# Deferred evacuation of the per-part PSUM sums: the ScalarE copies out of `bank_a` are queued in `add_up` and issued by a new `copy_sums` in the early parts, the drain between phases and the main parts

A Trainium2 kernel in Tile, reviewed for correctness before it was run.

## The reference

~~~python
import numpy as np
import jax
import jax.numpy as jnp
def _softmax(x, axis=-1):
    return jax.nn.softmax(x, axis=axis)
def _gelu(x):
    return jax.nn.gelu(x, approximate=True)
def _silu(x):
    return jax.nn.silu(x)
def _sigmoid(x):
    return jax.nn.sigmoid(x)
def _layernorm(x, axis=-1, eps=1e-05):
    m = jnp.mean(x, axis=axis, keepdims=True)
    v = jnp.var(x, axis=axis, keepdims=True)
    return (x - m) / jnp.sqrt(v + eps)
def _scatter_add(tgt, idx, src, axis=0):
    return tgt.at[idx].add(src)
def _segment_sum(src, seg, n):
    return jax.ops.segment_sum(src, seg, n)
kernel_name = 'mk_gnn_resnorm_d1_gnn_r8_b42399'
def setup_inputs(seed: int=0):
    np.random.seed(seed)
    _w = jnp.asarray
    def _rec_inputs():
        import jax
        import jax.numpy as jnp
        _gk = jax.random.key(seed)
        x = -0.000202 + 1 * jax.random.normal(jax.random.fold_in(_gk, 1), (12500, 128), jnp.float32)
        _s = jax.random.randint(jax.random.fold_in(_gk, 2), (200000,), 0, 12500, jnp.int32)
        _d = jax.random.randint(jax.random.fold_in(_gk, 3), (200000,), 0, 12500, jnp.int32)
        _loop = jnp.arange(12500, dtype=jnp.int32)
        src = jnp.concatenate([_s, _d, _loop])
        dst = jnp.concatenate([_d, _s, _loop])
        _o = jnp.argsort(dst, stable=True)
        src = src[_o]
        dst = dst[_o]
        return (x, src, dst)
    x, src, dst = _rec_inputs()
    def _L0_gnn_setup():
        import jax, jax.numpy as jnp
        import numpy as np
        N_NODES = 6250
        N_EDGES = 100000
        IN_FEAT = 128
        OUT_FEAT = 128
        key = jax.random.key(seed)
        ks = jax.random.split(key, 9)
        s = 1.0 / np.sqrt(IN_FEAT)
        return {'x': jax.random.normal(ks[0], (N_NODES, IN_FEAT), dtype=jnp.float32), 'src': jax.random.randint(ks[1], (N_EDGES,), 0, N_NODES), 'dst': jax.random.randint(ks[2], (N_EDGES,), 0, N_NODES), 'W1': jax.random.uniform(ks[3], (IN_FEAT, OUT_FEAT), jnp.float32, -s, s), 'b1': jax.random.uniform(ks[4], (OUT_FEAT,), jnp.float32, -s, s), 'W2': jax.random.uniform(ks[5], (OUT_FEAT, 1), jnp.float32, -s, s), 'b2': jax.random.uniform(ks[6], (1,), jnp.float32, -s, s), 'W4': jax.random.uniform(ks[7], (IN_FEAT, OUT_FEAT), jnp.float32, -s, s), 'b4': jax.random.uniform(ks[8], (OUT_FEAT,), jnp.float32, -s, s)}
    _L0_gnn_all = _L0_gnn_setup()
    _L0_gnn_in = {k: v for k, v in _L0_gnn_all.items() if k in ('W1', 'b1', 'W2', 'b2', 'W4', 'b4')}
    del _L0_gnn_all
    return {'x': x, 'src': src, 'dst': dst, 'L0_gnn_W1': _L0_gnn_in['W1'], 'L0_gnn_b1': _L0_gnn_in['b1'], 'L0_gnn_W2': _L0_gnn_in['W2'], 'L0_gnn_b2': _L0_gnn_in['b2'], 'L0_gnn_W4': _L0_gnn_in['W4'], 'L0_gnn_b4': _L0_gnn_in['b4']}
def reference(x, src, dst, L0_gnn_W1, L0_gnn_b1, L0_gnn_W2, L0_gnn_b2, L0_gnn_W4, L0_gnn_b4):
    import jax
    import jax.numpy as jnp
    def _L0_gnn_ref(x, src, dst, W1, b1, W2, b2, W4, b4):
        import jax, jax.numpy as jnp
        import numpy as np
        N_NODES = 6250
        N_EDGES = 100000
        IN_FEAT = 128
        OUT_FEAT = 128
        n_nodes = x.shape[0]
        theta = x[dst] - x[src]
        w = jax.nn.sigmoid(jax.nn.relu(theta @ W1 + b1) @ W2 + b2)
        w_theta = w * theta
        agg = jax.ops.segment_sum(w_theta, dst, num_segments=n_nodes)
        indeg = jax.ops.segment_sum(jnp.ones((dst.shape[0], 1), x.dtype), dst, num_segments=n_nodes)
        return agg + indeg * (x @ W4 + b4)
    x = _layernorm(x + _L0_gnn_ref(x, src, dst, L0_gnn_W1, L0_gnn_b1, L0_gnn_W2, L0_gnn_b2, L0_gnn_W4, L0_gnn_b4), axis=-1)
    return x
_drawn_inputs = setup_inputs
def setup_inputs(seed=0):
    import zlib
    import numpy as np
    out = dict(_drawn_inputs(seed))
    spreads = {}
    factors = {'L0_gnn_b1': 26.638}
    for name, (base, spread) in spreads.items():
        noise = np.random.default_rng([zlib.crc32(name.encode()), seed]).standard_normal(out[name].shape)
        drawn = base * np.exp(spread * noise) if base else spread * noise
        out[name] = jnp.asarray(drawn.astype(out[name].dtype))
    for name, factor in factors.items():
        out[name] = (out[name] * factor).astype(out[name].dtype)
    return out
~~~

## The kernel before

This version passed the check below.

Parts that the change does not touch are left out, as marked.

~~~python
from contextlib import ExitStack, contextmanager
import concourse.bass as bass
import concourse.tile as tile
from concourse import mybir
from concourse.bass import IndirectOffsetOnAxis, ds
from concourse.masks import make_identity
from concourse._compat import with_exitstack
F32 = mybir.dt.float32
BF16 = mybir.dt.bfloat16
F16 = mybir.dt.float16
I32 = mybir.dt.int32
U16 = mybir.dt.uint16
AF = mybir.ActivationFunctionType
OP = mybir.AluOpType
AX = mybir.AxisListType
SP = mybir.EngineType.SP
IN_ORDER = {mybir.EngineType.PE, mybir.EngineType.DVE, mybir.EngineType.Activation}
P = 128
D = 128
K = 8
J = K // 2
KV = 4
BE = K * P
SUB = 2
SW = 56
HALF = 64
AW = 130
ZW = 2 * AW
G = 4
TC = 8
TG = 7
NZ = 6
NW = 4
AHEAD = 4
LEAD = 3
LB = 5
NH = 8
NX = NH // 2
FIRST = P // K
MORE = 10
PLAIN = FIRST + MORE
HS = 16
HR = 40
HT = 2
HB = 8
HX = HB + SUB
RG = 4
HK = HR * HS
HQ = HK // P
HOT = P * HT
LEADS = (0, 1, 2, 2, 3, 4, 5, 6, 6, 7)
NU = 4
BP = J * P
RW = BP + HK
NO = 3
NY = 3
W0 = 4
LISTS = 2
S2 = P // LISTS
CE = 1656
HL = CE // LISTS
WL = HL + 1
BL = BE // LISTS
BPL = BL // 2
HE = HS // LISTS
HKL = HR * HE
BIG = 1 << 14
AREA = 1 << 14
TOP = (1 << 23) + 63 * AREA
MOVES = 9
LOW = 9
UNIT = 2.0 ** -23
REL = HOT << LOW
NOT = P
EPS = 1e-5
# ... lines 76 to 89 left out
):
    nc = tc.nc
    N = x.shape[0]
    E = src.shape[0]
    E1 = PLAIN * BE
    NS = PLAIN - (E1 - E) // CE
    NF = PLAIN + (E - E1) // CE
    TAIL = E - E1 - (NF - PLAIN) * CE
    NK = NS // SUB
    JT = -(-TAIL // (2 * P))
# ... lines 100 to 104 left out
    n0 = len(chunks) * P * TC
    while n0 < N:
        t = max(1, (N - n0) // P)
        p_ = min(P, (N - n0) // t)
        chunks.append((n0, p_, t))
        n0 += p_ * t
    const = ctx.enter_context(tc.tile_pool(name="const", bufs=1))
    dram = ctx.enter_context(tc.tile_pool(name="dram", bufs=1, space=bass.MemoryType.DRAM))
    z = dram.tile([N, 2 * D], F32, name="z")
    u_d = dram.tile([N, D], F32, name="u_d")
    ep = ctx.enter_context(tc.tile_pool(name="edges", bufs=1))
    pp = ctx.enter_context(tc.tile_pool(name="placed", bufs=2))
    sets = [(s0, min(S2, NS - s0), min(S2, NF - s0)) for s0 in range(PLAIN, NS, S2)]
    placed = {0: (const.tile([P, K, PLAIN], I32, name="src0"),
                  const.tile([P, K, PLAIN], BF16, name="rel0"), None)}
# ... lines 120 to 127 left out
    def load(i):
        s0, n, full = sets[i]
        es = ep.tile([P, WL], I32, name="es")
        ed = ep.tile([P, WL], I32, name="ed")
        dp = ep.tile([P, 1], I32, name="dp")
# ... lines 133 to 150 left out
    of_buf = const.tile([P, HT * RG * HB * HS], F32, name="of")
    tabs = const.tile([P, HR, HT, D], F32, name="tabs")
# ... lines 153 to 171 left out
    wts = const.tile([P, 2, D], F32, name="wts")
# ... lines 173 to 177 left out
    wni = const.tile([P, 2, D], F32, name="wni")
# ... lines 179 to 182 left out
    for name, v in (("w2_r", W2), ("b4_r", b4)):
        rows[name] = const.tile([P, D], F32, name=name)
# ... lines 185 to 187 left out
    b2_c = const.tile([P, 1], F32, name="b2_c")
# ... lines 189 to 192 left out
    ident_b = const.tile([P, P], BF16, name="ident_b")
    iota_row = const.tile([P, P], F32, name="iota_row")
    nc.gpsimd.iota(iota_row, pattern=[[1, P]], base=0, channel_multiplier=0,
                   allow_small_or_imprecise_dtypes=True)
    iota_p = const.tile([P, 1], F32, name="iota_p")
    nc.gpsimd.iota(iota_p, pattern=[[0, 1]], base=0, channel_multiplier=1,
                   allow_small_or_imprecise_dtypes=True)
    lag = const.tile([P, HALF], F32, name="lag")
# ... lines 201 to 215 left out
    places = const.tile([P, 1 << LOW], I32, name="places")
    nc.gpsimd.iota(places, pattern=[[1, 1 << LOW]], base=0, channel_multiplier=0)
    nc.vector.tensor_scalar(places, places, 1 << 29, None, op0=OP.bitwise_or)
    eps_c = const.tile([P, 1], F32, name="eps_c")
    nc.vector.memset(eps_c, EPS)
    ones_r = const.tile([1, P], F32, name="ones_r")
    nc.vector.memset(ones_r, 1.0)
    cps = ctx.enter_context(tc.tile_pool(name="ps_c", bufs=1, space=bass.MemoryType.PSUM))
    fix = cps.tile([P, 512], F32, name="fix")
# ... lines 225 to 228 left out
    own_f = const.tile([P, D], F32, name="own_f")
    gate = fix[:, 2 * P - 2 * K:2 * P].rearrange("p (i k) -> p i k", k=K)
    w2_f = w2_r.rearrange("p (o m) -> p o m", o=1)
    oh_all = const.tile([P, NO * RW], F32, name="oh")
    assert NO * BE <= NO * RW
    at_first = const.tile([P, PLAIN // SUB], F32, name="at_first")
    y2_buf = [const.tile([P, D], F32, name=f"y2{i}") for i in range(2 * NY)]
# ... lines 236 to 239 left out
    away = const.tile([P, 1], F32, name="away")
    mine = const.tile([P, 1], F32, name="mine")
    def constants():
        nc.vector.tensor_copy(ident_b, ident)
        nc.vector.tensor_scalar_mul(wneg, wts[:, 0, :], -1.0)
        nc.scalar.activation(fix[:, :HALF], iota_row[:, :HALF], AF.Copy)
        nc.scalar.activation(w2_b, w2_r, AF.Copy)
        half = const.tile([P, 1], F32, name="half")
        nc.vector.tensor_scalar(half, iota_p, float(HALF), -float(HALF), op0=OP.is_ge, op1=OP.mult)
# ... lines 249 to 254 left out
        nodes = const.tile([P, HT], F32, name="nodes")
        node_c = const.tile([P, 1], F32, name="node_c")
        nc.vector.tensor_scalar(node_c, iota_p, float(HT), None, op0=OP.mult)
        nc.vector.tensor_scalar(nodes, iota_row[:, :HT], node_c, -1.0, op0=OP.add, op1=OP.mult)
        most = const.tile([P, 1], F32, name="most")
        nc.vector.memset(most, float(SW + HKL))
        return nodes, most
    xw_buf = [const.tile([P, D], F32, name=f"xw{i}") for i in range(5)]
    u_buf = [const.tile([P, D], F32, name=f"u{i}") for i in range(3)]
    for t in xw_buf + u_buf:
        nc.vector.memset(t, 0.0)
    wxh_buf = [const.tile([P, HQ, AW], F32, name=f"wxh{i}") for i in range(3)]
# ... lines 267 to 269 left out
    xT_all = const.tile([P, HX, HK], F32, name="xT")
# ... lines 271 to 277 left out
    hot_src = const.tile([P, NU, RG * HB * HS], F16, name="hot_src")
    hots = {}
    zbuf = [const.tile([P, K, ZW], F32, name=f"zbuf{i}") for i in range(NZ)]
# ... lines 281 to 295 left out
    stage = [t[:, :, :2 * D] for t in zbuf[NX:]]
    stage.append(xT_flat[:, HX * HK - 2 * BE:].rearrange("p (k d) -> p k d", k=K))
    assert late_at + NS <= HX * HK - 2 * BE
    for i in range(NX, NZ):
# ... lines 300 to 302 left out
    def gather(s, eighth=None, behind=None):
# ... lines 304 to 307 left out
        for k in ks:
            if gathers:
                rest = nc.gpsimd.engine_nop()
                tc.add_manual_dep(
                    rest.ins, gathers[-1].ins.name,
                    mybir.DependencyInfo(mybir.DependencyClass.NoSync, mybir.DependencyReason.DATA),
                    reason="between two gathers")
                gathers.append(rest)
            ins = nc.gpsimd.indirect_dma_start(
                out=rows_of(s)[:, k, :], out_offset=None, in_=z if s >= NH else x,
# ... lines 318 to 320 left out
            if s < NH and 0 <= at < len(table_steps):
                waits.append((table_steps[at], mybir.DependencyClass.Sync))
            if behind is not None:
                waits.append((behind, mybir.DependencyClass.Sync))
            for other, kind in waits:
                tc.add_manual_dep(
                    ins.ins, other.ins.name,
                    mybir.DependencyInfo(kind, mybir.DependencyReason.DATA), reason="gathers' pace")
            gathers.append(ins)
    base_f = early(NS)[0:1, :]
    first_c = xT_flat[:, late_at:late_at + NS]
    first_b = const.tile([1, NS], I32, name="first_b")
    step_c = const.tile([P, NK], F32, name="step_c")
    nc.vector.memset(step_c[:, 0:1], 0.0)
    NB = 12
    bad = const.tile([P, 8 + NB * len(sets)], F32, name="bad")
    nc.vector.memset(bad, 0.0)
    def bases(c0, c1, ps):
# ... lines 339 to 342 left out
        pb = ps.tile([P, P * G], F32, name="pxa")[:, :c1 - c0]
# ... lines 344 to 371 left out
    def first_turned(t, ps):
        n = t.shape[0]
        f = turn_f[:n]
        nc.scalar.activation(f, t, AF.Copy)
        pt = ps.tile([P, P * G], F32, name="pxa")[:, :n]
        nc.tensor.transpose(pt, f, ident[:n, :n])
        return pt.rearrange("p (s k) -> p k s", k=K)
    def place_first_src(s0, m, ps, t):
        return nc.scalar.activation(placed[0][0][:, :, s0:s0 + m], first_turned(t, ps), AF.Copy)
    def place_first_dst(s0, m, ps, t):
        pt = first_turned(t, ps)
# ... lines 383 to 386 left out
        nc.vector.tensor_tensor(o, pt, spread_k(first_c), op=OP.subtract)
        nc.scalar.activation(placed[0][1][:, :, s0:s0 + m], o, AF.Copy)
        check(o, SW)
    def place(i, scratch, es, ed, dp):
# ... lines 391 to 395 left out
        c = ep.tile([P, 24], F32, name="col")
# ... lines 397 to 406 left out
        t = ep.tile([P, WL], F32, name="et")
        nc.scalar.activation(t[:, :HL], ed[:, :HL], AF.Identity, scale=float(BIG), bias=c[:, 0:1])
        left = ep.tile([P, WL], F32, name="ew")
# ... lines 410 to 414 left out
        C = -(-HL // 2)
        for j in range(2):
            at = slice(j * C, min(j * C + C, HL))
            m = at.stop - at.start
            step = ep.tile([P, C], F32, name="st")[:, :m]
            v.tensor_sub(step, ed[:, at.start + 1:at.stop + 1], ed[:, at])
            q = ep.tile([P, P * G], F32, name="eq")[:, :m]
# ... lines 422 to 432 left out
        key = ep.tile([P, WL], F32, name="ed")
# ... lines 434 to 445 left out
        was = ep.tile([P, WL], F32, name="es")
        v.tensor_scalar(was.bitcast(I32), turn, (HR - 1) << 23, None, op0=OP.bitwise_xor)
        yield "k"
        tops = ep.tile([P, WL], F32, name="ed")[:, :HKL].rearrange("p (r e) -> p r e", e=HE)
# ... lines 450 to 460 left out
        free = ep.tile([P, WL], F32, name="ew")
# ... lines 462 to 465 left out
        hd = ep.tile([P, P * G], F32, name="eq").bitcast(BF16)
# ... lines 467 to 478 left out
        hrel = pp.tile([P, S2, HQ], BF16, name="hrel")
        for q0 in range(0, HQ, G):
# ... lines 481 to 486 left out
            for at in (slice(h * S2, (h + 1) * S2) for h in range(LISTS)):
                nc.scalar.activation(hrel[at, :, q0:q0 + n_q].rearrange("p j q -> p q j"), pt[at, :, at],
                                     AF.Copy)
        hot_s = dram.tile([HR // RG, S2, LISTS, RG * HE], F16, name=f"hot_s{i}")
        rows_d = dram.tile([S2, RW], BF16, name=f"off_d{i}")
# ... lines 492 to 499 left out
        w = ep.tile([P, WL], I32, name="ed")
        NC = 4
        C = -(-WL // NC)
        assert 3 * C <= WL - HKL // 2 and 2 * HKL <= WL - HKL // 2
        for j in range(NC):
            at = slice(j * C, min(j * C + C, WL))
            m = at.stop - at.start
            pw = ep.tile([P, 2 * C + 1], F32, name="sc")
# ... lines 508 to 542 left out
        for r in range(MOVES):
            m = 1 << r
            u = ep.tile([P, WL], I32, name="ew" if r % 2 else "et")
            bit = ep.tile([P, WL], I32, name="ed" if r else "ew")
# ... lines 547 to 551 left out
        to = ep.tile([P, WL], I32, name="ed")[:, :BL]
# ... lines 553 to 555 left out
        off = ep.tile([P, P * G], F32, name="eq").bitcast(BF16)[:, :BPL]
# ... lines 557 to 560 left out
        t = ep.tile([P, WL], F32, name="ew")
        nc.scalar.activation(t[:, :BPL], to[:, :, 0], AF.Identity, bias=c[:, 1:2])
        v.tensor_scalar(t[:, BPL:BL], to[:, :, 1], float(NOT), None, op0=OP.is_ge)
        src_i = pp.tile([P, K, S2], I32, name="src_i")
        rel = pp.tile([P, K, S2], BF16, name="rel")
        low = ep.tile([P, WL], I32, name="es")[:, :BL]
        v.tensor_scalar(low, w[:, :BL], BIG - 1, None, op0=OP.bitwise_and)
        f = low.bitcast(F32)
        nc.scalar.activation(f, low, AF.Copy)
        ends = f.rearrange("p (e h) -> p h e", h=2)
        for e, to in ((ends, src_i), (t[:, :BL].rearrange("p (h e) -> p h e", h=2), rel)):
# ... lines 572 to 577 left out
            for h in range(2):
                nc.scalar.activation(
                    to[:, h], pt[:, h].rearrange("p k (l s) -> p l k s", l=LISTS), AF.Copy)
        placed[s0] = src_i, rel, rows_d
    with tc.manual_schedule(engines={SP}), tc.tile_pool(name="work", bufs=2) as wp, tc.tile_pool(
        name="ps_y", bufs=2, space=bass.MemoryType.PSUM
    ) as ps_y, tc.tile_pool(
        name="ps_l", bufs=1, space=bass.MemoryType.PSUM
    ) as ps_l:
        parts, blocks = {}, {}
        batch = []
        ready = []
        xTs = []
        def next_xT():
            xTs.append(xT_buf[len(xTs) % len(xT_buf)])
            return xTs[-1]
        turn_y = [0]
        def y_tile():
# ... lines 596 to 598 left out
            return ps_y.tile([P, G, D], F32, name="y")
        def bank(name="pxa"):
            return ps_l.tile([P, P * G], F32, name=name)
# ... lines 602 to 607 left out
        def table_chunk(c, xt):
# ... lines 609 to 611 left out
            for g0 in range(0, m, G):
# ... lines 613 to 615 left out
                for j in range(g):
                    pe = nc.tensor.transpose(px[:, j, :np_], xt[:np_, g0 + j, :], ident[:np_, :np_])
                table_steps.append(pe)
                xT = next_xT()
                nc.scalar.activation(xT[:, :g, :np_], px[:, :g, :np_], AF.Copy)
                py = y_tile()[:np_, :g]
                pu = ps_l.tile([P, G, D], F32, name="pd")[:np_, :g]
# ... lines 623 to 629 left out
                for j in range(g):
                    pe = nc.tensor.matmul(pu[:, j, :], xT[:, j, :np_], wts[:, 1, :],
                                          start=False, stop=j == g - 1)
                table_steps.append(pe)
                nc.scalar.activation(zt[:np_, at, :D], py, AF.Copy)
                nc.scalar.activation(us[:np_, at, :], pu, AF.Copy)
            act = nc.scalar.activation(zt[:np_, :m, D:], xt[:np_, :m, :], AF.Copy)
            for to, t in ((z, zt), (u_d, us)):
                nc.sync.dma_start(
# ... lines 639 to 646 left out
        def load_block(b):
            xw = xw_buf[b % len(xw_buf)]
            blocks[b] = {"first": [], "xw": xw}
            y2 = blocks[b]["y2"] = y2_buf[b % NY]
            y2b = blocks[b]["y2b"] = y2_buf[NY + b % NY] if b * SUB >= PLAIN else y2
            x2 = blocks[b]["x2"] = y2 if b >= W0 else x2_buf[b]
            for h in range(SUB):
                first = nc.values_load(
                    first_b[0:1, b * SUB + h:b * SUB + h + 1], engines=[SP], min_val=0, max_val=N - SW,
                    skip_runtime_bounds_check_because="first_b is at most N - SW")
                blocks[b]["first"].append(first)
                nc.sync.dma_start(xw[h * HALF:h * HALF + SW, :], x[ds(first, SW), :])
                rows = z[ds(first, SW), :D] if b >= W0 else x[ds(first, SW), :]
                to = y2b if h and b * SUB >= PLAIN else x2
                nc.sync.dma_start(to[h * HALF:h * HALF + SW, :], rows)
            if b * SUB >= PLAIN:
                (_, _, rows_d), i = set_of(b * SUB)
                to_all = wp.tile([P, RW], BF16, name="to_all")
                for h in range(SUB):
                    nc.sync.dma_start(
                        to_all[h * HALF:(h + 1) * HALF, :],
                        rows_d[i + h:i + h + 1, :].to_broadcast([HALF, RW]))
                blocks[b]["to_all"] = to_all
        def load_u(b):
            u = blocks[b]["u"] = u_buf[b % len(u_buf)]
            for h, first in enumerate(blocks[b]["first"]):
                nc.sync.dma_start(u[h * HALF:h * HALF + SW, :], u_d[ds(first, SW), :])
        xwT = early(P)
        def window(b):
            d = blocks[b]
            pw = bank()
            nc.tensor.transpose(pw[:, :P], d["x2"], ident)
            nc.scalar.activation(xwT, pw[:, :P], AF.Copy)
            pw = bank()
            nc.tensor.matmul(pw[:, :D], xwT, wts[:, 0, :], start=True, stop=True)
            for h in range(SUB):
                at = slice(h * HALF, h * HALF + SW)
                nc.scalar.activation(d["y2"][at], pw[at, :D], AF.Copy)
        def plain_oh(b):
            return oh_all[:, b % NO * BE:(b % NO + 1) * BE]
# ... lines 687 to 693 left out
        def place_one_hots():
            turned = const.tile([P, 1], F32, name="turned")
# ... lines 696 to 700 left out
        def one_hot(s, halves=(0, 1)):
# ... lines 702 to 714 left out
            if 0 in halves:
                newest_act[0] = nc.scalar.activation(
                    oh, blocks[b]["to_all"], AF.Abs, scale=mine, bias=away)
            if 1 in halves:
                newest_act[0] = nc.scalar.activation(oh, oh, AF.Relu, scale=-1.0, bias=1.0)
                for i in range(SUB):
                    parts[s + i] = {"oh": oh[i * HALF:(i + 1) * HALF]}
        def y_of(s):
            b, h = divmod(s, SUB)
            return blocks[b]["y2b" if h else "y2"][h * HALF:(h + 1) * HALF, :]
        def spread_y(s):
            d = parts[s]
            d["y"] = []
            for k0 in range(0, K, J):
                y = y_tile() if s < PLAIN - 1 else ps_y.tile([P, G, D], F32, name="y")
                d["y"].append(y)
                if s < NH:
                    px = bank().rearrange("p (k e) -> p k e", e=P)
                    for j in range(J):
                        nc.tensor.transpose(px[:, j, :], rows_of(s)[:, k0 + j, :], ident)
                    xT = next_xT()
                    nc.scalar.activation(xT, px[:, :J, :], AF.Copy)
                    for j in range(J):
                        nc.tensor.matmul(y[:, j, :], xT[:, j, :], wneg, start=j == 0, stop=False,
# ... lines 739 to 743 left out
        def one_hot_w(s):
            (_, rel, _), i = set_of(s)
            parts[s]["ow"] = []
            for k0 in range(0, K if s < PLAIN else J, J):
                ow = wp.tile([P, J, HALF], F32, name="ow", bufs=6)
                nc.vector.tensor_tensor(
                    ow, iota_f.to_broadcast([P, J, HALF]),
                    rel[:, k0:k0 + J, i:i + 1].to_broadcast([P, J, HALF]), op=OP.is_equal)
                parts[s]["ow"].append(ow)
        asks = [0]
        def ask(s, behind):
# ... lines 755 to 758 left out
        def logits(s):
            zs = rows_of(s)
            lg = parts[s]["lg"] = wp.tile([P, K, 1], F32, name="lg")
# ... lines 762 to 783 left out
        def gate_sums(s):
# ... lines 785 to 788 left out
            if s >= PLAIN:
                (_, rel, _), i = set_of(s)
                nc.scalar.activation(wx[:, J:, D + 1:], rel[:, J:, i:i + 1], AF.Copy)
        def scale_rows(s, tiles):
            wx = own_of(s)
            for i, k in enumerate(tiles):
                last = nc.scalar.activation(wx[:, k, :D], wx[:, k, :D], AF.Copy, scale=wx[:, k, D:D + 1])
                if i % 2:
                    ask(s, last)
# ... lines 798 to 812 left out
        for g, lead in enumerate(LEADS):
            for at in range(PLAIN - lead, NS, HB):
                fetches.append((max(at, PLAIN), g, min(at + HB, NS)))
        fetches.sort()
        fetches = [(*f, i) for i, f in enumerate(fetches)]
        EP = RG * HS
        def hot_load(f):
            i0, g, i1, i = f
            a = i0
            while a < i1:
                (hot_s, _, n), j = hot_set(a)
                m = min(i1 - a, n - j)
# ... lines 825 to 836 left out
        def hot_products(f):
# ... lines 838 to 841 left out
            pd = ps_l.tile([P, G, P], F32, name="pd").rearrange("p g e -> p (g e)")[:, :w]
# ... lines 843 to 848 left out
        def hot_out(f, pd):
# ... lines 850 to 853 left out
            a = i0
            while a < i1:
                j = (a - PLAIN) % HX
                m = min(i1 - a, HX - j)
                nc.scalar.activation(to[:, j:j + m, q, :, x:x + RG * HE], pd[:, a - i0:a - i0 + m], AF.Copy)
                a += m
        def tables():
# ... lines 861 to 868 left out
        def products_ahead(s, t):
            if t < NS:
                y = ps_y.tile([P, G, D], F32, name="y")
# ... lines 872 to 901 left out
        def hot_logits(s):
            lg = wp.tile([P, HQ, 1], F32, name="lgh")
            for q in range(HQ):
                h = wp.tile([P, D], F32, name="hh", bufs=1)
# ... lines 906 to 909 left out
        def hot_weights(s):
            wx = parts[s]["wxh"]
            for q in range(HQ):
                last = nc.scalar.activation(wx[:, q, :D], hot_x(s, q), AF.Copy, scale=wx[:, q, D:D + 1])
            ask(s, last)
            (_, hrel, _), j = hot_set(s)
            owh = parts[s]["owh"] = wp.tile([P, HQ, HALF], F32, name="owh", bufs=3)
# ... lines 917 to 919 left out
        def shift(b):
            sh = blocks[b]["sh"] = wp.tile([P, HALF], F32, name="sh")
# ... lines 922 to 926 left out
        bank_a = ps_l.tile([P, P * G], F32, name="pa")
        def sums_of(s):
            b, h = divmod(s, SUB)
            return bank_a[h * HALF:(h + 1) * HALF, b % 2 * AW:b % 2 * AW + AW]
        def rows_in(s):
            h = s % SUB
            return slice(h * HALF, (h + 1) * HALF)
# ... lines 934 to 938 left out
        def last_terms_of(s):
            d = parts.pop(s)
            terms = []
            if s < PLAIN:
                terms += [(d["ow"][1][:, k, :], own_of(s)[:, J + k, :]) for k in range(J)]
            else:
                terms += [(d["owh"][:, q, :], d["wxh"][:, q, :]) for q in range(HQ)]
            if s:
                at = rows_in(s - 1)
                terms.append((blocks[s // SUB]["sh"][at], blocks[(s - 1) // SUB]["a"][at]))
            return terms
        def add_up(s, t):
            both = []
            if s is not None:
                terms = terms_of(s)
                both.append([(sums_of(s), *x, i == 0, False) for i, x in enumerate(terms)])
            if t is not None:
                terms = last_terms_of(t)
                both.append([(sums_of(t), *x, False, i == len(terms) - 1) for i, x in enumerate(terms)])
            for i in range(max(len(x) for x in both)):
                for x in both:
                    if i < len(x):
                        to, one, w, first, last = x[i]
                        newest[0] = nc.tensor.matmul(to, one, w, start=first, stop=last)
            if t is not None:
                b, h = divmod(t, SUB)
                if h == 0:
                    blocks[b]["a"] = wp.tile([P, AW], F32, name="a", bufs=3)
                nc.scalar.activation(blocks[b]["a"][rows_in(t)], sums_of(t), AF.Copy)
        def own(b):
            d = blocks[b]
            a = d["a"]
            plain = b * SUB < PLAIN
            sw = wp.tile([P, 2], F32, name="sw")
            nc.scalar.activation(sw, a[:, D:], AF.Copy, bias=1.0)
            newest_act[0] = nc.scalar.activation(own_f, d["xw"], AF.Copy, scale=sw[:, 0:1])
            d["deg"] = a[:, D + 1:] if plain else sw[:, 1:]
        rooted = []
        minus = const.tile([P, LB], F32, name="minus")
        nc.vector.memset(minus, -0.5)
        def root():
            for sd, mv, of in rooted:
                m = len(of)
                ready.extend((first, vb, mv[:, j, 0:1], sd[:, j:j + 1])
                             for j, (first, vb) in enumerate(of))
            rooted.clear()
        def normalize(b):
            root()
            d = blocks[b]
            mine = own_f
            nc.vector.tensor_sub(mine, mine, d["a"][:, :D])
            if not batch:
                batch.append((wp.tile([P, LB, 2], F32, name="mv"), []))
            mv, of = batch[0]
            i = len(of)
            v = wp.tile([P, D], F32, name="v", bufs=LB + 1)
            nc.vector.scalar_tensor_tensor(
                v, d["u"], d["deg"], mine, op0=OP.mult, op1=OP.add)
            st = wp.tile([P, nc.vector.BN_STATS_DIM], F32, name="st")
            nc.vector.bn_stats(st, v)
            nc.vector.bn_aggr(mv[:, i, :], st)
            of.append((d["first"], v))
            left = NK - 1 - b
            if len(of) == LB or left < 3:
                m = len(of)
                sd = wp.tile([P, LB], F32, name="sd")
                for p in (
# ... lines 1006 to 1008 left out
                    tc.add_manual_dep(
                        p.ins, gathers[-1].ins.name,
                        mybir.DependencyInfo(mybir.DependencyClass.NoSync, mybir.DependencyReason.DATA),
                        reason="between two gathers")
                    gathers.append(p)
                rooted.append((sd, mv, of))
                batch.clear()
            if left < 3:
                root()
            for _ in range(min(1 if left >= 12 else 3, len(ready))):
                first, vb, mean, rstd = ready.pop(0)
                o = wp.tile([P, D], F32, name="o", bufs=2)
                nc.vector.tensor_scalar(o, vb, mean, rstd, op0=OP.subtract, op1=OP.mult)
# ... lines 1022 to 1028 left out
        def chunk():
            c = len(done)
            xts.extend(table_load(i) for i in range(len(xts), min(c + 3, len(chunks))))
            done.append(table_chunk(c, xts[c]))
        first = place_first_src(0, FIRST, ps_l, src_f)
        gathered = [0]
        def gather_first():
            while gathered[0] < AHEAD and (gathered[0] + 1) * len(chunks) <= (len(done) + 1) * NH:
                gather(gathered[0])
                gathered[0] += 1
# ... lines 1039 to 1053 left out
        def advance(kinds, n=1):
            for _ in range(n):
# ... lines 1056 to 1058 left out
                if steps[1] is None:
                    steps[0] = None
        while len(done) < len(chunks):
            chunk()
            gather_first()
# ... lines 1064 to 1084 left out
        def spend(kinds, most=NS):
            while most and credit[0] > 0 and steps[0] is not None and steps[1] in kinds:
                credit[0] -= cost[steps[1]]
                advance(kinds)
                most -= 1
        def early_part(s):
            b, h = divmod(s, SUB)
            if s == NH:
                tables()
            credit[0] = min(credit[0] + 8.0, 8.0) if s < PLAIN - 5 else 400.0
            spend("kc" if s < NH else "kcbsnmp")
            if s == PLAIN - 4:
                credit[0] = 400.0
                spend("kcbsnmzp")
                assert steps[0] is None
                credit[0] = 0.0
            now = 2 * (s - (PLAIN - 9))
            due = fetches[now:now + 2] if 0 <= now < len(LEADS) else []
            for f in due + [f for f in rest_of if max(f[0] - 5, PLAIN - 3) == s]:
                hot_load(f)
            if h == 0:
                fetch(b + 2)
                if b + 1 < W0:
                    window(b + 1)
                if b:
                    load_u(b - 1)
            if h == 1:
                load_dst((s + 3) // SUB)
            asks[0] = 0
            if s + AHEAD < NH:
                gather(s + AHEAD)
            if s:
                add_up(s - 1, s - 2 if s > 1 else None)
            one_hot_w(s)
            logits(s)
            if s + 1 < PLAIN:
                spread_y(s + 1)
            else:
                products_ahead(NS, PLAIN)
                products_ahead(PLAIN, PLAIN + 1)
            gate_sums(s)
            weigh(s)
            if s + 2 < PLAIN and h == 0:
                one_hot(s + 2)
            if h == 0:
                shift(b)
            if h and b:
                own(b - 1)
            if h == 0 and b > 1:
                normalize(b - 2)
            for f in due:
                hot_tiles(f)
                hot_out(f, hot_products(f))
            if tiled:
                f = tiled.pop()
                opened.append((f, hot_products(f)))
            if opened:
                hot_out(*opened.pop())
            now = due_at(s, 3)
            for f in now[:-1]:
                hot_tiles(f)
                hot_out(f, hot_products(f))
            for f in now[-1:]:
                hot_tiles(f)
                if s == PLAIN - 1:
                    opened.append((f, hot_products(f)))
                else:
                    tiled.append(f)
            if s + 2 >= PLAIN:
                one_hot(PLAIN + 2 * h)
        for s in range(PLAIN):
            early_part(s)
        load_u(PLAIN // SUB - 1)
        normalize(PLAIN // SUB - 2)
        add_up(PLAIN - 1, PLAIN - 2)
        add_up(None, PLAIN - 1)
        own(PLAIN // SUB - 1)
        normalize(PLAIN // SUB - 1)
        def part(s):
            b, h = divmod(s, SUB)
            asks[0] = 0
            credit[0] = min(credit[0] + (3.3 if s < PLAIN + S2 else 2.85), 6.0)
            if s in turns:
                edges[s + 3] = turns[s], load(turns[s])
            if s in edges:
                i, loaded = edges.pop(s)
                assert steps[0] is None
                steps[:] = place(i, lambda: bank("last"), *loaded), "k"
            for f in rest_of:
                if f[0] - 5 == s:
                    hot_load(f)
            if h == 0:
                fetch(b + 2)
                if b - 1 in blocks and "u" not in blocks[b - 1]:
                    load_u(b - 1)
            ended = h == 1 and PLAIN // SUB <= b - 1 < NK
            closed = h == 0 and PLAIN // SUB <= b - 2 < NK
            if opened:
                hot_out(*opened.pop())
            now = due_at(s, 3)
            if now:
                hot_tiles(now[0])
            if s < NS:
                logits(s)
            if PLAIN <= s - 1 < NS:
                add_up(s - 1, s - 2 if s - 2 >= PLAIN else None)
            if s == NS:
                add_up(None, NS - 1)
            if now:
                opened.append((now[0], hot_products(now[0])))
            if s < NS:
                open_gate(s)
                gate_sums(s)
            if s < NS:
                weigh_rest(s, 0)
                hot_logits(s)
                weigh(s)
                hot_weights(s)
                one_hot_w(s)
                if now[1:]:
                    hot_out(*opened.pop())
                    hot_tiles(now[1])
                weigh_rest(s, 1)
                advance("p")
                products_ahead(s + 1, s + 2)
                if now[1:]:
                    opened.append((now[1], hot_products(now[1])))
            if ended and s < NS:
                own(b - 1)
            if h == 0 and s + 4 < NS:
                one_hot(s + 4, (0,))
            if h == 0 and s < NS:
                shift(b)
            if h == 1 and s + 3 < NS:
                one_hot(s + 3, (1,))
            if closed:
                normalize(b - 2)
            if s == NS:
                own(NK - 1)
                normalize(NK - 1)
            ask(s, newest_act[0])
            spend("kcbsnmz")
        with tc.manual_schedule(engines=IN_ORDER):
            for s in range(PLAIN, NS + 1):
                part(s)
    bad_i = const.tile([P, 1], I32, name="bad_i")
    with tc.tile_pool(name="post_ps", bufs=1, space=bass.MemoryType.PSUM) as pps:
        one = const.tile([P, 1], F32, name="one")
        nc.vector.tensor_reduce(one, bad, AX.X, OP.max)
        pb = pps.tile([P, P], F32, name="pb2")
        nc.tensor.transpose(pb, one.to_broadcast([P, P]), ident)
        nc.vector.tensor_reduce(one, pb, AX.X, OP.max)
        nc.vector.tensor_scalar(bad_i, one, 0.0, None, op0=OP.is_gt)
    flag = nc.values_load(bad_i[0:1, 0:1], min_val=0, max_val=1)
    with tc.If(flag > 0):
        any_dst(tc, x, out, src, dst, wneg, wts, b1, W2, b2_c, b4, b4_r, ident, iota_row, iota_p, eps_c)
def any_dst(tc, x, out, src, dst, wneg, wts, b1, W2, b2_c, b4, b4_r, ident, iota_row, iota_p, eps_c):
    nc = tc.nc
    N = x.shape[0]
    E = src.shape[0]
    NT = -(-N // P)
    NF = N // P
    NR = (NT + 1) * P
    groups = [(t, min(TG, NF - t), P) for t in range(0, NF, TG)]
    if N % P:
        groups.append((NF, 1, N % P))
    with tc.tile_pool(name="g_dram", bufs=1, space=bass.MemoryType.DRAM) as dram:
        z = dram.tile([NR, 2 * D], F32, name="z")
        acc = dram.tile([NR, AW], F32, name="acc")
        with tc.tile_pool(name="g_pre", bufs=1) as ep:
            ZW = 3 * AW
            zero = ep.tile([P, ZW], F32, name="zero")
# ... lines 1257 to 1264 left out
        with tc.tile_pool(name="g_tab", bufs=2) as tp, tc.tile_pool(
            name="g_tab_ps", bufs=2, space=bass.MemoryType.PSUM
        ) as tps:
            for t0, nt, n in groups:
                xs = tp.tile([P, TG, D], F32, name="gx")
# ... lines 1270 to 1274 left out
                ny = tp.tile([P, TG, D], F32, name="gny")
                for j in range(nt):
                    px = tps.tile([P, P], F32, name="gpx")
                    nc.tensor.transpose(px[:, :n], xs[:n, j, :], ident[:n, :n])
                    xT = tp.tile([P, P], F32, name="gxT")
                    nc.scalar.activation(xT[:, :n], px[:, :n], AF.Copy)
                    py = tps.tile([P, D], F32, name="gpy")
                    nc.tensor.matmul(py[:n], xT[:, :n], wneg, start=True, stop=True)
                    nc.scalar.activation(ny[:n, j, :], py[:n], AF.Copy)
                nc.sync.dma_start(rows[:, :, :D], ny[:n, :nt, :])
        with tc.tile_pool(name="gen1", bufs=1) as g1, tc.tile_pool(
            name="gen", bufs=2
        ) as gp, tc.tile_pool(name="gen_ps", bufs=2, space=bass.MemoryType.PSUM) as gps:
            lower = g1.tile([P, P], F32, name="lower")
            nc.vector.tensor_scalar(lower, iota_row, iota_p, None, op0=OP.is_lt)
            spare = g1.tile([P, 1], F32, name="spare")
            nc.vector.tensor_scalar(spare, iota_p, float(N), None, op0=OP.add)
            b1_r = g1.tile([P, D], F32, name="b1_r")
            w2_r = g1.tile([P, D], F32, name="w2_r")
# ... lines 1294 to 1296 left out
            def block(e0, n_k, n_p):
                n_e = n_k * n_p
                si = gp.tile([P, K], I32, name="gsi")
                di = gp.tile([P, K], I32, name="gdi")
# ... lines 1301 to 1304 left out
                df = gp.tile([P, K], F32, name="gdf")
                nc.vector.tensor_copy(df[:n_p, :n_k], di[:n_p, :n_k])
                for k, n in enumerate([n_p] * n_k):
                    zs = gp.tile([P, 2 * D], F32, name="gzs")
                    zd = gp.tile([P, 2 * D], F32, name="gzd")
# ... lines 1310 to 1313 left out
                    h = gp.tile([P, D], F32, name="gh")
                    nc.vector.tensor_sub(h[:n], zs[:n, :D], zd[:n, :D])
                    nc.vector.tensor_add(h[:n], h[:n], b1_r[:n])
                    hs = gp.tile([P, D], F32, name="ghs")
                    lg = gp.tile([P, 1], F32, name="glg")
                    nc.vector.scalar_tensor_tensor(
                        hs[:n], h[:n], 0.0, w2_r[:n], op0=OP.max, op1=OP.mult, accum_out=lg[:n])
                    m = gp.tile([P, AW], F32, name="gm")
# ... lines 1322 to 1325 left out
                    pd = gps.tile([P, P], F32, name="gpd")
                    nc.tensor.transpose(pd[:, :n], df[:n, k:k + 1].to_broadcast([n, P]),
                                        ident[:n, :n])
                    same = gp.tile([P, P], F32, name="gsame")
                    nc.vector.tensor_scalar(same[:n, :n], pd[:n, :n], df[:n, k:k + 1], None,
                                            op0=OP.is_equal)
                    pm = gps.tile([P, AW], F32, name="gpm")
                    nc.tensor.matmul(pm[:n], same[:n, :n], m[:n], start=True, stop=True)
                    a = gp.tile([P, AW], F32, name="ga")
                    nc.scalar.activation(a[:n], pm[:n], AF.Copy)
                    e = gp.tile([P, P], F32, name="ge")
                    c = gp.tile([P, 4], F32, name="gc")
# ... lines 1338 to 1343 left out
                    to = gp.tile([P, 1], I32, name="gto")
# ... lines 1345 to 1355 left out
        with tc.tile_pool(name="g_fin", bufs=2) as fp, tc.tile_pool(
            name="g_fin_ps", bufs=2, space=bass.MemoryType.PSUM
        ) as fps:
            for t0, nt, n in groups:
                for j in range(nt):
                    r0 = (t0 + j) * P
                    a = fp.tile([P, AW], F32, name="fa")
                    nc.sync.dma_start(a[:n], acc[r0:r0 + n, :])
                    xs = fp.tile([P, D], F32, name="fx")
                    nc.sync.dma_start(xs[:n], x[r0:r0 + n, :])
                    px = fps.tile([P, P], F32, name="fpx")
                    nc.tensor.transpose(px[:, :n], xs[:n], ident[:n, :n])
                    xT = fp.tile([P, P], F32, name="fxT")
                    nc.scalar.activation(xT[:, :n], px[:, :n], AF.Copy)
                    py = fps.tile([P, D], F32, name="fpy")
                    nc.tensor.matmul(py[:n], xT[:, :n], wts[:, 1, :], start=True, stop=True)
                    u = fp.tile([P, D], F32, name="fu")
                    nc.vector.tensor_add(u[:n], py[:n], b4_r[:n])
                    sw = fp.tile([P, 1], F32, name="fsw")
                    nc.vector.tensor_scalar(sw[:n], a[:n, D:D + 1], 1.0, None, op0=OP.add)
                    v = fp.tile([P, D], F32, name="fv")
# ... lines 1377 to 1380 left out
                    st = fp.tile([P, nc.vector.BN_STATS_DIM], F32, name="fst")
                    nc.vector.bn_stats(st[:n], v[:n])
                    mv = fp.tile([P, 2], F32, name="fmv")
                    nc.vector.bn_aggr(mv[:n], st[:n])
                    sd = fp.tile([P, 1], F32, name="fsd")
                    nc.scalar.activation(sd[:n], mv[:n, 1:2], AF.Sqrt, bias=eps_c[:n])
                    nc.vector.reciprocal(sd[:n], sd[:n])
                    o = fp.tile([P, D], F32, name="fo")
# ... lines 1389 to 1391 left out
_INS = ['x', 'src', 'dst', 'L0_gnn_W1', 'L0_gnn_b1', 'L0_gnn_W2', 'L0_gnn_b2', 'L0_gnn_W4', 'L0_gnn_b4']
def kernel(**inputs):
# ... lines 1394 to 1398 left out
    for name in _INS:
        a = _np.ascontiguousarray(inputs[name])
        arrays[f"in_{name}_dram"] = a
        args.append(nc.dram_tensor(f"in_{name}_dram", a.shape, mybir.dt.from_np(a.dtype), kind="ExternalInput").ap())
    shape = tuple(inputs['x'].shape)
    args.append(nc.dram_tensor("out_0_dram", shape, F32, kind="ExternalOutput").ap())
# ... lines 1405 to 1409 left out
~~~

## The change

`add_up` used to issue the ScalarE copy of a finished part's sums as soon as its last matmul was traced. Because ScalarE runs in program order in the main phase, that copy held up the gate and row-scaling work behind it while TensorE finished. The copy is now recorded in `summed` and issued by `copy_sums()`. In the main phase this happens after `weigh_rest(s, 1)`, so ScalarE can do independent work first; the early phase keeps its old order by calling it right after `add_up`.

~~~diff
--- before.py
+++ after.py
@@ -963,9 +963,14 @@
             if t is not None:
                 b, h = divmod(t, SUB)
                 if h == 0:
                     blocks[b]["a"] = wp.tile([P, AW], F32, name="a", bufs=3)
-                nc.scalar.activation(blocks[b]["a"][rows_in(t)], sums_of(t), AF.Copy)
+                summed.append(t)
+        summed = []
+        def copy_sums():
+            while summed:
+                t = summed.pop(0)
+                nc.scalar.activation(blocks[t // SUB]["a"][rows_in(t)], sums_of(t), AF.Copy)
         def own(b):
             d = blocks[b]
             a = d["a"]
             plain = b * SUB < PLAIN
@@ -1114,8 +1119,9 @@
             if s + AHEAD < NH:
                 gather(s + AHEAD)
             if s:
                 add_up(s - 1, s - 2 if s > 1 else None)
+                copy_sums()
             one_hot_w(s)
             logits(s)
             if s + 1 < PLAIN:
                 spread_y(s + 1)
@@ -1156,9 +1162,11 @@
             early_part(s)
         load_u(PLAIN // SUB - 1)
         normalize(PLAIN // SUB - 2)
         add_up(PLAIN - 1, PLAIN - 2)
+        copy_sums()
         add_up(None, PLAIN - 1)
+        copy_sums()
         own(PLAIN // SUB - 1)
         normalize(PLAIN // SUB - 1)
         def part(s):
             b, h = divmod(s, SUB)
@@ -1204,12 +1212,14 @@
                 if now[1:]:
                     hot_out(*opened.pop())
                     hot_tiles(now[1])
                 weigh_rest(s, 1)
+                copy_sums()
                 advance("p")
                 products_ahead(s + 1, s + 2)
                 if now[1:]:
                     opened.append((now[1], hot_products(now[1])))
+            copy_sums()
             if ended and s < NS:
                 own(b - 1)
             if h == 0 and s + 4 < NS:
                 one_hot(s + 4, (0,))
~~~

## The check

The check is the build for the chip, then a run in the instruction-level simulator with its race detector on. The run must end, and the outputs must be finite and agree with the reference within bounds. The ways it can end:

A. it passes
B. a data race: two accesses to the same memory (SBUF, PSUM or DRAM) that nothing orders, a PSUM bank conflict among them
C. a semaphore race: a wait that different increments can meet, or an increment or clear that is not ordered with a wait and can change what the wait sees
D. deadlock or hang: instructions wait on each other for ever, whether the build finds the cycle, the simulator stops, or the run times out
E. NaN or inf turns up in an output or on the way
F. wrong values: finite, but they differ from the reference by more than the check allows
G. a read of memory that was never written or still holds another tile's data, or an access out of bounds
H. the build refuses the kernel: no space, an operand or instruction that the hardware rules do not allow, or a check of the builder such as low-precision accumulation
I. the chip stops the program with an error

## The review, before the run

The arithmetic of the copy is unchanged. What moves is its place in the trace, and Tile derives dependencies from trace order. So every reader of `blocks[..]["a"]` and every later writer of `bank_a` must be checked against the new position.

**Readers of `a`.** There are three. `last_terms_of(s)` reads `blocks[(s - 1) // SUB]["a"][at]` as a matmul operand. `own(b)` and `normalize(b)` read the whole block.

**Sizes.** E = 412500, PLAIN = 26, E1 = 26624, CE = 1656. The floor of -385876 / 1656 is -234, so NS = 260 and NK = 130. The last part is 259 (b = 129, h = 1), and 258 is h = 0 of the same block.

**Early parts.** `copy_sums()` directly follows `add_up(s - 1, ...)`, so the order is the old one. Safe.

**Drain between the phases.** `add_up(PLAIN - 1, PLAIN - 2)`, `copy_sums()`, `add_up(None, PLAIN - 1)`, `copy_sums()`. The second call needs `a` of part 24, and it has been copied. Safe.

**Main parts, s < NS.** `add_up(s - 1, s - 2)` finishes part s-2 and reads `a` of part s-3. That copy was traced in `part(s - 1)`. At s = 28 the reader wants part 25, copied in the drain. `own(b - 1)` at h = 1 needs parts s-3 and s-2, and `copy_sums()` precedes it. Safe.

**Last trip, s = NS = 260.** This is the least trustworthy place. Two calls run back to back:
- `add_up(s - 1, ...)` is `add_up(259, 258)`. Since 258 has h = 0, it creates a new `blocks[129]["a"]` and only appends 258 to `summed`.
- `if s == NS: add_up(None, NS - 1)` then calls `last_terms_of(259)`. Its final term is `blocks[129]["sh"][0:64]` with `blocks[129]["a"][0:64]`.

Before the change the copy of 258 stood between the two. Now `summed` is [258, 259], and the first `copy_sums()` reached is the one after the `if s < NS` block. The carry matmul for part 259 is therefore traced before any write to that tile.

No read-after-write edge can exist, because the writer comes later; the later copy would instead be ordered behind the read. Tag `a` has `bufs=3`, so this block rotates onto the slot that block 126 used. The bytes belong to an earlier tile, and the simulator refuses such a read. If it were allowed, part 259 would receive block 126's sums as carry. If Tile cannot place a tile that is read before its first write, the failure would instead surface at build.

**PSUM `bank_a`.** Parts s and s-2 share 64 partitions and use different columns (`b % 2 * AW`). The Trainium skill's PSUM page says a starting matmul clears written-bits over bank and quadrants but leaves data. A pending copy of s-2 therefore still sees its sums. That copy is also traced before the next `add_up`, and Tile serializes the ScalarE copy and the later TensorE matmuls, which use one bank of the one tile `bank_a`. On the last trip 258 and 259 are in different halves. Safe.

**Slots of `a`.** Block b is first written in `part(2b + 2)`. Block b-3 was last read by `normalize(b - 3)` in `part(2b - 2)`. No slot deadlock in steady state.

**In-order engines.** For s < NS the deferred copy precedes `advance("p")` and `products_ahead`, and nothing before it on TensorE or VectorE in that part needs the rows of `a` that it fills. No cycle.

**Closure.** `summed = []` is assigned after `add_up` is defined but before any call. Fine.

**Semaphores.** None are written by hand. DMA pacing through `newest_act` is untouched, because this copy never updated it.

Chances: A 3, B 3, C 1, D 12, E 4, F 7, G 63, H 6, I 1.

Forecast: G.

## The result

The version read memory that it had not written, or went out of bounds.

~~~text
RuntimeError: Attempt to read data for sbuf tensor a_37421 (id: 3366) accessed memory that's potentially conflicting with
  - a_36850 (line 966, id: 3288)
~~~

## The repair

A later version passed the same check. Against the failing version:

~~~diff
--- before.py
+++ after.py
@@ -1191,18 +1191,19 @@
                 hot_out(*opened.pop())
             now = due_at(s, 3)
             if now:
                 hot_tiles(now[0])
             if s < NS:
                 logits(s)
             if PLAIN <= s - 1 < NS:
                 add_up(s - 1, s - 2 if s - 2 >= PLAIN else None)
             if s == NS:
+                copy_sums()
                 add_up(None, NS - 1)
             if now:
                 opened.append((now[0], hot_products(now[0])))
             if s < NS:
                 open_gate(s)
                 gate_sums(s)
             if s < NS:
                 weigh_rest(s, 0)
                 hot_logits(s)
~~~

## Why

**The fault.** The change splits an action that `add_up` used to finish by itself. Before, `add_up(s, t)` traced the last matmuls of part t and then at once the ScalarE copy of `sums_of(t)` into `blocks[b]["a"][rows_in(t)]`. After, it only runs `summed.append(t)`, and the copy waits for the next `copy_sums()`.

That is safe only if a `copy_sums()` stands between each `add_up` and the next one that needs the copied rows. The need comes from `last_terms_of(s)`, whose last term reads `blocks[(s - 1) // SUB]["a"][at]`, the sums of the part before.

**Where it breaks.** E is 2 · 200000 + 12500 = 412500, PLAIN is 16 + 10 = 26, and E1 is 26 · 1024 = 26624. (26624 − 412500) // 1656 is −234, so NS = 260. In `part(260)` both guards hold:

1. `PLAIN <= s - 1 < NS` holds, so `add_up(259, 258)` runs. Part 258 is block 129, h = 0, so the line `blocks[b]["a"] = wp.tile([P, AW], F32, name="a", bufs=3)` makes a new tile. 258 is appended to `summed`, and nothing is written to the tile.
2. `if s == NS: add_up(None, NS - 1)` runs next. `last_terms_of(259)` reads `blocks[258 // 2]["a"][0:64]`, which is that same unwritten tile.
3. Only the `copy_sums()` after the `if s < NS` block traces the copy of 258, after the read.

On every earlier trip of `part`, the two `copy_sums()` calls run before the next part's `add_up`. In the early parts and the drain, a `copy_sums()` follows each `add_up` directly. The last trip is the only one with two `add_up` calls and nothing between them.

**The message.** It reports a read of `a_37421` that conflicts with `a_36850`, made at line 966. By the hunk header, line 966 is the `wp.tile(... name="a", bufs=3)` line. Both tiles therefore have the tag `a`, and the bytes read still belonged to an earlier block's sums. With three slots, plain rotation would make that block 126; the message does not say which block it was.

**The repair.** Its single line puts `copy_sums()` ahead of `add_up(None, NS - 1)`. `summed` then holds only 258, so the copy is traced before the carry matmul, the tile gets its slot by a write, and the read depends on that write. Part 259 is copied by the later `copy_sums()`, still ahead of `own(NK - 1)`. This restores the old order of part 258's copy and the carry matmul that reads it, so it is a cure and not a silencing of the check. The repair contains nothing else, and the later version passed.

**Not settled.** The message names no instruction and no part. That the reader is the carry matmul of part 259 follows from the code order and from the repair. How Tile came to give an address to a tile whose first traced use is a read is not shown. The run does not show what the deferral gains in time.

## On a chip

Probably harm there too: the last part's carry would be taken from whatever the slot held, probably an older block's sums, with no ordering behind the copy meant to fill it, so rows of the last window could come out wrong though finite. This rests on the traced order in the code; no chip run is shown.

## The review in hindsight

The review was right in place, mechanism and letter. What decided it was treating `part(NS)` as a trip of its own instead of extending the steady-state argument to it. It computed NS = 260, saw that both guards hold, and wrote: "Now `summed` is [258, 259], and the first `copy_sums()` reached is the one after the `if s < NS` block."

It then used `bufs=3` to say that the bytes would belong to an earlier tile of tag `a`, which is what the tool reported. It kept a build failure or deadlock open as the alternative, since a tile read before its first write might not be placed at all. The run settled that in favour of the read check. Its identification of block 126 as the earlier owner is a rotation count which the message neither confirms nor denies.

## What to carry to other kernels

When a write is taken out of a helper and deferred to a flush, list every call of the helper and check that a flush stands between it and the next reader in trace order. Walk the first and last trips separately: here the only bad trip was the final one, where two calls run back to back and the usual flush is behind a guard that is false. In a pool with rotating slots, a read traced before the tile's first write can land on an earlier tile's bytes, because the write that should order it has not been traced yet.
